# A change to a kernel

A Trainium2 kernel in Tile. Each change is traced through the code before it is run; then its result is given, and at the end why.

## The inputs

From the reference program:

~~~python
kernel_name = 'mk_prb_d2_jaxref_r4_6b225a'
~~~

The reference program's inputs, by name, type and shape:

~~~text
L0_attn_x: float32 [2, 2048, 256]
L0_attn_c_attn_w: float32 [256, 768]
L0_attn_c_attn_b: float32 [768]
L0_attn_c_proj_w: float32 [256, 256]
L0_attn_c_proj_b: float32 [256]
L0_ffn_ln_g: float32 [256]
L0_ffn_ln_b: float32 [256]
L0_ffn_abel_w: float32 [256, 256]
L0_ffn_abel_b: float32 [256]
L0_ffn_gate_w_moe: float32 [256, 8]
L0_ffn_gate_b_moe: float32 [8]
L0_ffn_w1: float32 [8, 256, 1024]
L0_ffn_b1: float32 [8, 1024]
L0_ffn_w2: float32 [8, 1024, 256]
L0_ffn_b2: float32 [8, 256]
L0_ffn_gens: float32 [3, 256, 256]
L0_ffn_mix_w: float32 [512, 1]
L0_ffn_mix_b: float32 [1]
L1_attn_in_proj_w: float32 [1024, 256]
L1_attn_conv_w: float32 [512, 1, 4]
L1_attn_conv_b: float32 [512]
L1_attn_x_proj_w: float32 [48, 512]
L1_attn_dt_proj_w: float32 [512, 16]
L1_attn_dt_proj_b: float32 [512]
L1_attn_A_log: float32 [512, 16]
L1_attn_D: float32 [512]
L1_attn_out_proj_w: float32 [256, 512]
L1_ffn_weight: float32 [256, 256]
L1_ffn_alpha: float32 [1]
L1_ffn_bias: float32 [256]
~~~

## The kernel

This version passes the check below. Parts that the changes do not touch are left out, as marked.

~~~python
import math
from contextlib import ExitStack
import numpy as np
import concourse.bass as bass
import concourse.tile as tile
from concourse import mybir
from concourse.masks import make_identity
from concourse._compat import with_exitstack
F32 = mybir.dt.float32
F32R = mybir.dt.float32r
AF = mybir.ActivationFunctionType
ALU = mybir.AluOpType
AX = mybir.AxisListType
PSUM = bass.MemoryType.PSUM
DRAM = bass.MemoryType.DRAM
P = 128
B = 2
S = 2048
D = 256
NT = B * S // P
TPB = S // P
CH = 512
H = 16
HS = 16
HP = P // 2
NG = 4
E = 8
DF = 1024
NF = DF // P
TOP = 2
SL = 256
MT = (TOP * B * S + E * (SL - 1)) // SL
FULL = TOP * B * S // SL + E // 2 + 1
KT = B * S // SL
DI = 512
NB = DI // P
DS = 16
DC = 4
DR = 16
EPS = 1e-5
BIG = 3.0e38
TERMS = 15
THETA = 2.0
FEW = 4
SQUARINGS = 18
NAN_NORM = 3.925724783138660 * 2.0**17
_COLS = {}
_ROWS = {}
def _place(table, sizes):
    at = 0
    for name, n in sizes:
        table[name] = (at, at + n)
        at += n
    return at
NCOLS = _place(
# ... lines 56 to 69 left out
NROWS = _place(
# ... lines 71 to 85 left out
def tile_model(ctx: ExitStack, tc: tile.TileContext, t, out):
    nc = tc.nc
    const = ctx.enter_context(tc.tile_pool(name="const", bufs=1))
    cols = const.tile([P, NCOLS], F32, name="cols")
    nc.scalar.dma_start(cols, t["cols"])
    rows = const.tile([P, NROWS], F32, name="rows")
    nc.scalar.dma_start(rows, t["rows"].partition_broadcast(P))
    def col(name):
        a, z = _COLS[name]
        return cols[:, a:z]
    def row(name):
        a, z = _ROWS[name]
        return rows[:, a:z]
    ident = const.tile([P, P], F32, name="ident")
    make_identity(nc, ident)
    ones = const.tile([P, P], F32, name="ones")
    nc.gpsimd.memset(ones, 1.0)
    rot = const.tile([P, 2, D], F32, name="rot")
    def rstd_of(pool, mv, n, name):
        r = pool.tile([P, n], F32, tag="rstd", name=name)
        nc.vector.tensor_scalar(r, mv[:, :, 1], EPS, None, ALU.add)
        nc.scalar.activation(r, r, AF.Sqrt)
        nc.vector.reciprocal(r, r)
        return r
    def stats_of(pool, src, n, name):
        st = pool.tile([P, n, 6], F32, tag="st", name=f"st_{name}")
        mv = pool.tile([P, n, 2], F32, tag="mv", name=f"mv_{name}")
        for i in range(n):
            nc.vector.bn_stats(st[:, i, :], src[:, i, :])
            nc.vector.bn_aggr(mv[:, i, :], st[:, i, :])
        return mv
    def normalised(pool, src, mv, r, n, tag, name):
        y = pool.tile([P, n, D], F32, tag=tag, name=name)
        for i in range(n):
            nc.vector.tensor_scalar(
                y[:, i, :], src[:, i, :], mv[:, i, 0:1], r[:, i : i + 1], ALU.subtract, ALU.mult
            )
        return y
    x_tiles = t["x"].rearrange("(n p) d -> p n d", p=P)
    out_tiles = out.rearrange("(n p) d -> p n d", p=P)
    QT = CH // P
    NCH = NT // QT
    keep = ctx.enter_context(tc.tile_pool(name="keep", bufs=1))
    scr = ctx.enter_context(tc.tile_pool(name="scr", bufs=1, space=DRAM))
    sab = keep.tile([P, NT], F32, name="sab")
    rw = keep.tile([P, 2], F32, name="rw")
    with ExitStack() as c0:
        xp = c0.enter_context(tc.tile_pool(name="xp", bufs=1))
        xa = xp.tile([P, NT, D], F32, name="xa")
        stage = c0.enter_context(tc.tile_pool(name="stage", bufs=2))
        xa_d = scr.tile([P, NT, D], F32, name="xa_d")
        n2_d = scr.tile([P, NT, D], F32, name="n2_d")
        ab_d = scr.tile([P, NT, D], F32, name="ab_d")
        x_d = scr.tile([MT * SL, D], F32, name="x_d")
        y_d = scr.tile([MT * SL, D], F32, name="y_d")
        qk_d = scr.tile([2, 2, D, B * S], F32, name="qk_d")
        with tc.tile_pool(name="vs", bufs=1) as vsp, tc.tile_pool(name="qk", bufs=3) as qk:
            stacks = {}
            v = vsp.tile([P, NT, H, HS + 1], F32, name="v")
            nc.gpsimd.memset(v[:, :, :, HS], 1.0)
            with tc.tile_pool(name="pa", bufs=2) as pa, tc.tile_pool(
                name="pa_w", bufs=1
            ) as pa_w, tc.tile_pool(name="pa_ps", bufs=3, space=PSUM) as pa_ps, tc.tile_pool(
                name="pa_pa", bufs=5, space=PSUM
            ) as pa_pa:
# ... lines 151 to 153 left out
                aw = pa_w.tile([P, 2, D + E], F32, name="aw")
                nc.sync.dma_start(aw[:, :, 0:D], t["abel_w"])
                nc.sync.dma_start(aw[:, :, D:], t["gate_w"])
                onesr = pa_w.tile([P, P], F32R, name="onesr_a")
                nc.vector.tensor_copy(onesr, ones)
                ba = parts_row(nc, pa_w, ident, (row("abel_b"), row("gate_b")), "ba")
                wv = pa_w.tile([P, 2, D], F32, name="wv")
                nc.sync.dma_start(wv, t["wv"])
                wd, bd = [], []
                for name in ("q", "k"):
                    ws = pa_w.tile([P, 2, NG, P], F32, tag="ws", name=f"w{name}")
                    nc.sync.dma_start(ws, t[f"w{name}"])
                    wt = pa_w.tile([P, 2, D], F32, name=f"w{name}d")
# ... lines 167 to 171 left out
                    bt = pa_w.tile([P, 2], F32, name=f"b{name}d")
# ... lines 173 to 181 left out
                zero = pa_w.tile([P, 1, D], F32, name="zero")
# ... lines 183 to 185 left out
                lg = keep.tile([P, NT, E], F32, name="lg")
                for c in range(NCH):
# ... lines 188 to 199 left out
                    x1 = pa.tile([P, 2, CH], F32, tag="x1", name=f"x1_{c}")
                    x2 = pa.tile([P, 2, CH], F32, tag="x2", name=f"x2_{c}")
                    for k in range(2):
                        p1 = pa_ps.tile([P, CH], F32, tag="tr", name=f"p1_{c}_{k}")
                        p2 = pa_ps.tile([P, CH], F32, tag="tr", name=f"p2_{c}_{k}")
# ... lines 205 to 218 left out
                    for i, name in enumerate(("q", "k")):
                        for m in range(2):
                            ps = pa_pa.tile([P, CH], F32, tag="ab", name=f"{name}_{c}_{m}")
# ... lines 222 to 229 left out
                            parts = pa.tile([P, 2, CH], F32R, tag="parts", bufs=3, name=f"{name}p_{c}_{m}")
# ... lines 231 to 242 left out
                    for h in range(2):
                        ps = pa_pa.tile([P, 2, D], F32, tag="ab", name=f"v_{c}_{h}")
# ... lines 245 to 261 left out
                    ab = pa.tile([P, QT, D], F32, tag="ab", name=f"ab_{c}")
                    for i in range(QT):
                        ps = pa_pa.tile([P, D + E], F32, tag="ab", name=f"abp_{c}_{i}")
# ... lines 265 to 275 left out
                    am = pa.tile([P, QT, D], F32, tag="am", name=f"am_{c}")
# ... lines 277 to 302 left out
def exponential(tc, t, g, row, ident, ones, pool, ps_pool, tag, out):
    nc = tc.nc
    shape = [P, 2, D]
    def sb(name):
        return pool.tile(shape, F32, tag=f"{name}{g}", bufs=1, name=f"{name}{g}")
    def product(lt, r, name):
        ps = ps_pool.tile(shape, F32, tag=tag, name=f"{name}_{g}")
        for m in range(2):
            for k in range(2):
                nc.tensor.matmul(
                    ps[:, m, :],
                    lhsT=lt[:, k, m * P : (m + 1) * P],
                    rhs=r[:, k, :],
                    start=(k == 0),
                    stop=(k == 1),
                )
        return ps
    def transposed(r, name):
        ps = ps_pool.tile(shape, F32, tag=tag, name=f"{name}_{g}")
        for m in range(2):
            for k in range(2):
                nc.tensor.transpose(
                    ps[:, k, m * P : (m + 1) * P], r[:, m, k * P : (k + 1) * P], ident
                )
        return ps
    a, at = sb("ga"), sb("gat")
# ... lines 329 to 333 left out
    ps = ps_pool.tile(shape, F32, tag=tag, name=f"nrm{g}")
    for k in range(2):
        nc.tensor.matmul(ps[:, 0, :], lhsT=ones, rhs=ab[:, k, :], start=(k == 0), stop=(k == 1))
    norm = pool.tile([P, 1], F32, bufs=1, name=f"norm{g}")
    nc.vector.tensor_reduce(norm, ps[:, 0, :], AX.X, ALU.max)
    on = pool.tile([P, SQUARINGS], F32, bufs=1, name=f"on{g}")
    nc.vector.tensor_scalar(on, row("thr"), norm, None, ALU.is_lt)
    off = pool.tile([P, SQUARINGS], F32, bufs=1, name=f"off{g}")
    nc.vector.tensor_scalar(off, on, -0.5, 1.0, ALU.mult, ALU.add)
    down = pool.tile([P, SQUARINGS], F32, bufs=1, name=f"down{g}")
    nc.vector.tensor_tensor_scan(down, off, off, 1.0, ALU.mult, ALU.bypass)
    scale = down[:, SQUARINGS - 1 : SQUARINGS]
    nc.vector.tensor_scalar(off, on, -1.0, 1.0, ALU.mult, ALU.add)
    fine = pool.tile([P, 2], F32, bufs=1, name=f"fine{g}")
# ... lines 348 to 384 left out
    def squarings(js):
        for j in js:
            nc.scalar.activation(was, r, AF.Copy, scale=off[:, j : j + 1])
            ps = product(rt, r, f"q{j}")
            nc.vector.scalar_tensor_tensor(r, ps, on[:, j : j + 1], was, ALU.mult, ALU.add)
            yield
            nc.scalar.copy(rt, transposed(r, f"rt{j}"))
            yield
    out[g] = (r, rt, on[:, FEW : FEW + 1], squarings)
def rotation(tc, t, row, ident, ones, pool, ps_pool, tag, rot, rw):
    nc = tc.nc
    done = {}
    def woven(going):
        while going:
            for x in list(going):
                if next(x, going) is going:
                    going.remove(x)
                else:
                    yield
    yield from woven([exponential(tc, t, g, row, ident, ones, pool, ps_pool, tag, done) for g in range(3)])
    many = pool.tile([P, 1], F32, name="many")
    nc.vector.tensor_tensor(many, done[0][2], done[1][2], ALU.add)
    nc.vector.tensor_tensor(many, many, done[2][2], ALU.add)
    count = pool.tile([P, 1], mybir.dt.int32, name="count")
# ... lines 409 to 414 left out
        for _ in woven([done[g][3](range(SQUARINGS - 1, FEW - 1, -1)) for g in range(3)]):
# ... lines 416 to 418 left out
    def product(lt, r, name):
        ps = ps_pool.tile([P, 2, D], F32, tag=tag, name=name)
        for m in range(2):
            for k in range(2):
                nc.tensor.matmul(
                    ps[:, m, :],
                    lhsT=lt[:, k, m * P : (m + 1) * P],
                    rhs=r[:, k, :],
                    start=(k == 0),
                    stop=(k == 1),
                )
        return ps
    ps = product(done[1][0], done[0][1], "left_ps")
    left = pool.tile([P, 2, D], F32, tag="g30", bufs=1, name="left")
# ... lines 433 to 436 left out
    turned = pool.tile([P, 2, D], F32, tag="g21", bufs=1, name="turned")
    nc.scalar.copy(turned, product(done[2][0], left, "turned_ps"))
    mw = pool.tile([P, 2], F32, bufs=1, name="mw")
# ... lines 440 to 442 left out
    ps = ps_pool.tile([P, 2], F32, tag=tag, name="rw_ps")
# ... lines 444 to 454 left out
def parts_row(nc, pool, ident, pieces, name, spare=None):
    n = sum(p.shape[-1] for p in pieces)
    pool_t, tags = spare or (pool, (f"{name}_hi", f"{name}_lo"))
    hi = pool_t.tile([P, n], F32R, tag=tags[0], name=f"{name}_hi")
    lo = pool_t.tile([P, n], F32, tag=tags[1], name=f"{name}_lo")
    at = 0
# ... lines 461 to 466 left out
    both = pool.tile([P, n], F32R, name=f"{name}_parts")
    nc.vector.scalar_tensor_tensor(both, hi.bitcast(F32), ident[:, 0:1], lo, ALU.mult, ALU.add)
    return both
def stages():
    return [(b, pr) for b in range(B) for pr in range(H // 2)]
def stacked(nc, pool, qk_d, s):
    b, pr = stages()[s]
    both = []
    for i, name in enumerate(("q", "k")):
        st = pool.tile([P, S], F32R, tag=name, name=f"{name}_{s}")
# ... lines 477 to 485 left out
def attention(tc, t, ident, ones, qk, qk_d, stacks, v, xa, router):
    nc = tc.nc
    NJ = S // CH
    QT = CH // P
    HC = CH // 2
    BF = mybir.dt.bfloat16
    LAG = 22
    with ExitStack() as ctx:
        w = ctx.enter_context(tc.tile_pool(name="at_w", bufs=1))
        vp = ctx.enter_context(tc.tile_pool(name="at_v", bufs=2))
        pp = ctx.enter_context(tc.tile_pool(name="at_p", bufs=4))
        sm = ctx.enter_context(tc.tile_pool(name="at_s", bufs=2))
        rt = ctx.enter_context(tc.tile_pool(name="rt", bufs=1))
        ps_s = ctx.enter_context(tc.tile_pool(name="at_ps", bufs=3, space=PSUM))
        ps_v = ctx.enter_context(tc.tile_pool(name="at_pv", bufs=1, space=PSUM))
        ps_m = ctx.enter_context(tc.tile_pool(name="at_pm", bufs=1, space=PSUM))
        wo = w.tile([P, 2, D], F32, name="wo")
# ... lines 503 to 508 left out
        mask = w.tile([P, P], F32, name="mask")
# ... lines 510 to 519 left out
        zeros = w.tile([P, P], BF, name="zeros")
        nc.gpsimd.memset(zeros, 0.0)
        pv = ps_v.tile([P, HC], F32, name="pv")
# ... lines 523 to 529 left out
        onesr = w.tile([P, P], F32R, name="onesr")
        nc.vector.tensor_copy(onesr, ones)
        places = []
        for i in range(2):
            pl = w.tile([P, P], F32, name=f"place{i}")
            nc.gpsimd.memset(pl, 0.0)
            places.append(pl)
        mine = w.tile([P, QT], F32, name="mine_q")
# ... lines 538 to 540 left out
        mine2 = w.tile([P, QT], F32, name="mine_q2")
# ... lines 542 to 548 left out
        def maxima(s):
            qT, kT = stacks[s]
            for j in range(NJ):
                u = f"{s}_{j}"
                best = sm.tile([P, QT, 2, NJ], F32, tag="best", name=f"best_{u}")
                for i in range(QT):
                    qs = slice(j * CH + i * P, j * CH + (i + 1) * P)
                    for c in range(j + 1):
                        n = CH if c < j else (i + 1) * P
                        ps = ps_s.tile([P, 2, CH], F32, tag="sc", name=f"m_{u}_{i}_{c}")
# ... lines 559 to 574 left out
                        if (i, c) == (QT - 1, j):
                            top = sm.tile([P, QT, 2], F32, tag="top", name=f"top_{u}")
# ... lines 577 to 579 left out
                            hi = sm.tile([P, QT, 2], F32R, tag="hi", name=f"hi_{u}")
# ... lines 581 to 587 left out
                            def turn(u=u, j=j):
                                pt = ps_m.tile([P, P], F32, tag="misc", name=f"mt_{u}")
                                nc.tensor.transpose(pt, places[j % 2], ident)
                                tp = tops[s, j] = sm.tile(
                                    [P, CH], F32R, tag="tops", bufs=5, name=f"tops_{u}"
                                )
                                for q in range(QT):
                                    nc.scalar.activation(
                                        tp[:, q * P : (q + 1) * P], pt, AF.Copy, scale=mine[:, q : q + 1]
                                    )
                            turns.insert(0, turn)
                        yield
        def attend(s, attn):
# ... lines 601 to 616 left out
            def finish(j, raw):
                u = f"{s}_{j}"
                tr = ps_m.tile([P, 2, 2, 2, 32], F32, tag="misc", name=f"tr_{u}")
# ... lines 620 to 623 left out
                inv = sm.tile([P, 2, 2, 2], F32, tag="inv", name=f"inv_{u}")
# ... lines 625 to 635 left out
            def leave(j):
                raw = sm.tile([P, HC], F32, tag="raw", name=f"raw_{s}_{j}")
                nc.scalar.copy(raw, pv)
                turns.append(lambda: finish(j, raw))
            for j in range(NJ):
                if pr == 0:
                    attn[j] = vp.tile([P, QT, D], F32, tag="attn", bufs=4, name=f"attn_{b}_{j}")
                tp = tops.pop((s, j))
                for kb in range(QT * (j + 1)):
                    off = max(0, kb - QT * j) * P
                    ps = ps_s.tile([P, 2, CH], F32, tag="sc", name=f"s_{s}_{j}_{kb}")
                    pt = pp.tile([P, 2, CH], F32, tag="pt", name=f"p_{s}_{j}_{kb}")
# ... lines 648 to 676 left out
        def output(b, j, attn):
            aT = sm.tile([P, 2, CH], F32, tag="aT", bufs=1, name=f"aT_{b}_{j}")
            for k in range(2):
                ps = ps_m.tile([P, CH], F32, tag="misc", name=f"aTp_{b}_{j}_{k}")
# ... lines 681 to 686 left out
            for c in range(2):
                po = ps_m.tile([P, 2, D], F32, tag="misc", name=f"po_{b}_{j}_{c}")
# ... lines 689 to 703 left out
        def first():
            for s in range(n_stages):
                if s + 1 < n_stages and s + 1 not in stacks:
                    stacks[s + 1] = stacked(nc, qk, qk_d, s + 1)
                yield from maxima(s)
        def second():
            for s in range(n_stages):
                yield from attend(s, attn)
        routing = router(rt, ps_m)
        n_units = n_stages * QT * NJ * (NJ + 1) // 2
        one, two = first(), second()
        tiles = (x for tick in range(n_units + LAG) for x in ((two,) if tick >= LAG else ()) + (one,))
        now = ()
        for at, x in enumerate(tiles):
# ... lines 718 to 742 left out
def route(tc, row, ones, lg, n2_d, x_d, keep, stage, gp, ps_m, out):
    nc = tc.nc
    full = [P, NT, E]
    wts = keep.tile([P, TOP, NT], F32, name="wts")
    slots = keep.tile([P, TOP, NT], mybir.dt.int32, name="slots")
    wrow = keep.tile([P, MT], mybir.dt.int32, name="wrow")
    who = keep.tile([P, MT], F32, name="who")
    used = keep.tile([P, 1], mybir.dt.int32, name="used")
    out.extend((lg, wts, slots, wrow, who, used))
    iota = row("iota").unsqueeze(1).to_broadcast(full)
    late = gp.tile([P, E], F32, name="late")
    nc.vector.tensor_scalar(late, row("iota"), float(E), None, ALU.add)
    late = late.unsqueeze(1).to_broadcast(full)
    tri = gp.tile([P, P], F32, name="tri")
# ... lines 757 to 766 left out
    pid = ps_m.tile([P, 1], F32, tag="misc", name="pid")
    nc.tensor.matmul(pid, lhsT=tri, rhs=ones[:, 0:1], start=True, stop=True)
    pid_sb = gp.tile([P, 1], F32, name="pid_sb")
    nc.scalar.copy(pid_sb, pid)
    yield
    tmp = gp.tile(full, F32, name="tmp")
    best, picks = [], []
    for i in range(TOP):
        m = gp.tile([P, NT], F32, name=f"best{i}")
# ... lines 776 to 781 left out
        at = gp.tile([P, NT], F32, name=f"at{i}")
        nc.vector.tensor_reduce(at, tmp, AX.X, ALU.min)
        yield
        pick = gp.tile(full, F32, name=f"pick{i}")
# ... lines 786 to 792 left out
    both = gp.tile(full, F32, name="both")
    nc.vector.tensor_tensor(both, picks[0], picks[1], ALU.add)
    yield
    sums = ps_m.tile([P, 2, NT, E], F32, tag="misc", name="sums")
# ... lines 797 to 804 left out
    sums_sb = gp.tile([P, 2, NT, E], F32, name="sums_sb")
# ... lines 806 to 809 left out
    upto = gp.tile([P, E, NT], F32, name="upto")
# ... lines 811 to 816 left out
    steps = gp.tile([P, KT], F32, name="steps")
# ... lines 818 to 821 left out
    over = gp.tile([P, E, KT], F32, name="over")
# ... lines 823 to 829 left out
    tiles = gp.tile([P, E], F32, name="tiles")
    nc.vector.tensor_reduce(tiles, over, AX.X, ALU.add)
    ends = gp.tile([P, E], F32, name="ends")
    nc.vector.tensor_tensor_scan(ends, ones[:, 0:E], tiles, 0.0, ALU.mult, ALU.add)
    nc.vector.tensor_copy(used, ends[:, E - 1 : E])
    base = gp.tile([P, E], F32, name="base")
# ... lines 836 to 838 left out
    place = gp.tile(full, F32, name="place")
# ... lines 840 to 845 left out
    for i in range(TOP):
        nc.vector.tensor_tensor(tmp, place, picks[i], ALU.mult)
        at = gp.tile([P, NT], F32, name=f"slot{i}")
# ... lines 849 to 853 left out
    def load(n):
        rows = stage.tile([P, D], F32, tag="rows", name=f"rows_{n}")
        nc.sync.dma_start(rows, n2_d[:, n, :])
        coming.append(rows)
# ... lines 858 to 875 left out
    for _ in rest:
        yield
def finish_route(tc, ones, gp, ends, pid_sb, best, wts, wrow, who):
    nc = tc.nc
    num = gp.tile([P, MT], F32, name="num")
    nc.vector.tensor_tensor_scan(num, ones[:, 0:MT], ones[:, 0:MT], 0.0, ALU.mult, ALU.add)
    past = gp.tile([P, MT, E - 1], F32, name="past")
# ... lines 883 to 890 left out
    wr = gp.tile([P, MT], F32, name="wr")
# ... lines 892 to 902 left out
def experts(tc, t, col, row, ident, ones, xa, xa_d, rot, rw, x_d, y_d, routes):
    nc = tc.nc
    wrow, who, used = routes[3:6]
    with ExitStack() as ctx:
        mp = ctx.enter_context(tc.tile_pool(name="mo", bufs=1))
# ... lines 908 to 910 left out
        b1s = mp.tile([P, MT, NF], F32, name="b1s")
        hot = mp.tile([P, MT, E], F32, name="hot")
# ... lines 913 to 918 left out
        b2 = mp.tile([P, D], F32, name="b2")
# ... lines 920 to 922 left out
        b2h = mp.tile([P, D], F32R, name="b2h")
        nc.vector.tensor_copy(b2h, b2)
        nc.vector.tensor_tensor(b2, b2, b2h.bitcast(F32), ALU.subtract)
        mine = mp.tile([P, 3, E], F32, name="mine")
# ... lines 927 to 929 left out
        half = mp.tile([P, 2], F32, name="half")
        nc.vector.tensor_reduce(half, mine[:, 0:2, :], AX.X, ALU.add)
        nc.vector.tensor_scalar(b2, b2, half[:, 1:2], None, ALU.mult)
        b2p = mp.tile([P, D], F32R, name="b2p")
        nc.vector.scalar_tensor_tensor(b2p, b2h.bitcast(F32), half[:, 0:1], b2, ALU.mult, ALU.add)
        b1 = col("b1").rearrange("p (e f) -> p f e", f=NF)
        part = mp.tile([P, MT, E], F32, name="part")
# ... lines 937 to 944 left out
        own = mp.tile([P, MT], F32, name="own")
        nc.vector.tensor_reduce(own, part, AX.X, ALU.add)
        ownr = mp.tile([P, MT], F32R, name="ownr")
        nc.vector.tensor_copy(ownr, own)
        none = mp.tile([P, D], F32, name="none")
# ... lines 950 to 952 left out
        with ExitStack() as c1:
            wp = c1.enter_context(tc.tile_pool(name="mo_w", bufs=3))
            hp = c1.enter_context(tc.tile_pool(name="mo_h", bufs=2))
            ps_x = c1.enter_context(tc.tile_pool(name="mo_px", bufs=2, space=PSUM))
            ps_h = c1.enter_context(tc.tile_pool(name="mo_ph", bufs=3, space=PSUM))
            ps_o = c1.enter_context(tc.tile_pool(name="mo_po", bufs=2, space=PSUM))
            ps_e = c1.enter_context(tc.tile_pool(name="mo_pe", bufs=1, space=PSUM))
            ep = c1.enter_context(tc.tile_pool(name="mo_e", bufs=1))
# ... lines 961 to 963 left out
            def expert_tile(i):
                w1 = wp.tile([P, 2 * DF], F32, tag="w1", name=f"w1_{i}")
                w2 = wp.tile([P, NF * D], F32, tag="w2", name=f"w2_{i}")
# ... lines 967 to 973 left out
                xg = hp.tile([P, 2, D], F32, tag="xg", name=f"xg_{i}")
# ... lines 975 to 977 left out
                px = ps_x.tile([P, 2, SL], F32, tag="x", name=f"px_{i}")
# ... lines 979 to 983 left out
                xT = hp.tile([P, 2, SL], F32, tag="xT", name=f"xT_{i}")
# ... lines 985 to 993 left out
                hT = hp.tile([P, NF, SL], F32, tag="hT", name=f"hT_{i}")
                for f in range(NF):
                    ph = ps_h.tile([P, SL], F32, tag="h", name=f"h_{i}_{f}")
# ... lines 997 to 1007 left out
                po = ps_o.tile([P, 2, D], F32, tag="o", name=f"o_{i}")
# ... lines 1009 to 1024 left out
                yt = hp.tile([P, 2, D], F32, tag="yt", name=f"yt_{i}")
# ... lines 1026 to 1037 left out
def mix_and_state_space(tc, t, col, row, ident, ones, rot, routes, sab, rw, y_d, ab_d, xa_d, out_tiles):
    nc = tc.nc
    NC = S // CH
    QT = CH // P
    NU = NB * DS // 4
    C4 = P // 4
    full = [P, NB, CH]
    with ExitStack() as ctx:
        w = ctx.enter_context(tc.tile_pool(name="ss_w", bufs=1))
        one = ctx.enter_context(tc.tile_pool(name="ss_1", bufs=1))
        two = ctx.enter_context(tc.tile_pool(name="ss_2", bufs=2))
        bcp = ctx.enter_context(tc.tile_pool(name="ss_bc", bufs=4))
        wk = ctx.enter_context(tc.tile_pool(name="ss_k", bufs=1))
        xcp = ctx.enter_context(tc.tile_pool(name="ss_x", bufs=4))
        dr = ctx.enter_context(tc.tile_pool(name="ss_d", bufs=2, space=DRAM))
        ps_y = ctx.enter_context(tc.tile_pool(name="ss_py", bufs=1, space=PSUM))
        ps_u = ctx.enter_context(tc.tile_pool(name="ss_pu", bufs=1, space=PSUM))
        ps_m = ctx.enter_context(tc.tile_pool(name="ss_pm", bufs=2, space=PSUM))
        w_in = w.tile([P, 2, 2 * DI], F32, name="w_in")
        nc.sync.dma_start(w_in, t["in_proj"])
        w_x = w.tile([P, NB, DR + 2 * DS], F32, name="w_x")
        for to, fr in ((0, 0), (DR, DR + DS), (DR + DS, DR)):
            nc.sync.dma_start(w_x[:, :, to : to + DS], t["x_proj"][:, :, fr : fr + DS])
        w_dt = w.tile([DR + 2 * DS, DI], F32, name="w_dt")
# ... lines 1062 to 1066 left out
        w_out = w.tile([P, NB, D], F32, name="w_out")
        nc.sync.dma_start(w_out, t["out_proj"])
        a_neg = w.tile([P, 4, NU], F32, name="a_neg")
# ... lines 1070 to 1078 left out
        sel = w.tile([P, C4], F32, name="sel")
        nc.vector.tensor_reduce(sel, ident.rearrange("p (r c) -> p c r", r=4), AX.X, ALU.add)
        decay = [w.tile(full, F32, name=f"decay{i}") for i in range(2)]
        for x in decay:
            nc.gpsimd.memset(x[:, :, 0:1], 0.0)
        dmat = w.tile([P, NB, P], F32, name="dmat")
        for m in range(NB):
            nc.vector.tensor_scalar(dmat[:, m, :], ident, col("d")[:, m : m + 1], None, ALU.mult)
        taps = w.tile([P, NB * DC, P], F32, name="taps")
# ... lines 1088 to 1090 left out
        onesr = w.tile([P, P], F32R, name="onesr_s")
        nc.vector.tensor_copy(onesr, ones)
        bp = parts_row(nc, w, ident, (row("bias"),), "bias", (one, ("k", "xr")))
        nmb = w.tile([P, 1], F32, name="nmb")
        nc.vector.tensor_scalar(nmb, row("mix_b"), -1.0, None, ALU.mult)
        eps = w.tile([P, 1], F32, name="eps")
        nc.gpsimd.memset(eps, EPS)
        wt = one.tile([P, 2, D], F32, tag="k", name="wt")
        nc.sync.dma_start(wt, t["weight"])
        tern = w.tile([P, 2, D], F32, name="tern")
        nc.scalar.activation(tern, wt, AF.Abs)
        part = w.tile([P, 1], F32, name="part")
        nc.vector.tensor_reduce(part, tern, AX.XY, ALU.add)
        ps = ps_m.tile([P, 1], F32, tag="mm", name="absum")
        nc.tensor.matmul(ps, lhsT=ones, rhs=part, start=True, stop=True)
        lim = w.tile([P, 2], F32, name="lim")
# ... lines 1107 to 1113 left out
        for b in range(B):
            cr = w.tile([P, NU, 4], F32, name=f"carry{b}")
            nc.gpsimd.memset(cr, 0.0)
            carry.append(cr)
            tl = w.tile([P, NB, DC - 1], F32, name=f"tail{b}")
            nc.gpsimd.memset(tl, 0.0)
            tail.append(tl)
        held = []
        def settle(n=0):
            while len(held) > n:
                take, ps = held.pop(0)
                take(ps)
        def mm(name, shape=(P, CH)):
            settle(1)
            return ps_m.tile(list(shape), F32, tag="mm", name=name)
        def issued(ps, take):
            settle(0)
            held.append((take, ps))
        def project(m, xnT, name):
            ps = mm(name)
            for k in range(2):
                nc.tensor.matmul(
                    ps,
                    lhsT=w_in[:, k, m * P : (m + 1) * P],
                    rhs=xnT[:, k, :],
                    start=(k == 0),
                    stop=(k == 1),
                )
            return ps
        def mix(at):
# ... lines 1144 to 1146 left out
            ys = one.tile([P, TOP, QT, D], F32, tag="ys", name=f"ys_{u}")
# ... lines 1148 to 1164 left out
            ab = one.tile([P, QT, D], F32, tag="k", name=f"ab_{u}")
            nc.sync.dma_start(ab, ab_d[:, n0 : n0 + QT, :])
            xc = m_["xc"] = xcp.tile([P, QT, D], F32, tag="xc", name=f"xc_{u}")
# ... lines 1168 to 1190 left out
            g = one.tile([P, 2, QT], F32, tag="g", bufs=2, name=f"g_{u}")
            def sigmoid(ps):
                nc.scalar.activation(g[:, 0, :], ps, AF.Exp, scale=-1.0, bias=nmb)
                nc.scalar.activation(g[:, 1, :], g[:, 0, :], AF.Identity, bias=1.0)
                nc.vector.reciprocal(g[:, 0, :], g[:, 1, :])
                nc.scalar.activation(g[:, 1, :], g[:, 0, :], AF.Identity, scale=-1.0, bias=1.0)
# ... lines 1197 to 1207 left out
                def add(ps, h=h):
                    for i in range(2):
                        n = 2 * h + i
                        nc.vector.scalar_tensor_tensor(
                            xc[:, n, :], ps[:, i, :], g[:, 0, n : n + 1], xc[:, n, :], ALU.mult, ALU.add
                        )
# ... lines 1214 to 1221 left out
            mv = one.tile([P, QT, 2], F32, tag="mv", bufs=2, name=f"mv3_{u}")
            st = one.tile([P, QT, 6], F32, tag="st", bufs=2, name=f"st3_{u}")
# ... lines 1224 to 1227 left out
            r = one.tile([P, 2, QT], F32, tag="r", bufs=3, name=f"r3_{u}")
# ... lines 1229 to 1231 left out
            nm = one.tile([P, QT], F32, tag="nm", bufs=3, name=f"nm3_{u}")
            nc.gpsimd.tensor_tensor(nm, mv[:, :, 0], r[:, 1, :], ALU.mult)
            yield
            n3 = one.tile([P, QT, D], F32, tag="k", name=f"n3_{u}")
# ... lines 1236 to 1240 left out
            xnT = m_["xnT"] = two.tile([P, 2, CH], F32, tag="xnT", bufs=3, name=f"xnT_{u}")
# ... lines 1242 to 1251 left out
        def ahead(at):
# ... lines 1253 to 1256 left out
            xr = one.tile([P, NB, CH + DC - 1], F32, tag="xr", name=f"xr_{u}")
# ... lines 1258 to 1266 left out
            xs = m_["xs"] = two.tile(full, F32, tag="xs", name=f"xs_{u}")
            for m in range(NB):
# ... lines 1269 to 1277 left out
                issued(
                    ps,
                    lambda ps, m=m: nc.scalar.activation(
                        xs[:, m, :], ps, AF.Identity, bias=col("conv_b")[:, m : m + 1]
                    ),
                )
                yield
            settle()
            nc.scalar.activation(xs, xs, AF.Silu)
            yield
            ps = mm(f"xp_{u}", (DR + 2 * DS, CH))
            for m in range(NB):
                nc.tensor.matmul(
                    ps, lhsT=w_x[:, m, :], rhs=xs[:, m, :], start=(m == 0), stop=(m == NB - 1)
                )
            xp = m_["xp"] = two.tile([DR + 2 * DS, CH], F32, tag="xp", name=f"xp_sb_{u}")
            c_d = m_["c_d"] = dr.tile([DS, CH], F32, tag="c_d", name=f"c_d_{u}")
            def out_of(ps):
                nc.scalar.copy(xp, ps)
                nc.sync.dma_start(c_d, xp[DR : DR + DS, :])
            issued(ps, out_of)
            yield
            settle()
            dt = one.tile(full, F32, tag="dt", name=f"dt_{u}")
            for m in range(NB):
                ps = mm(f"dt_{u}_{m}")
                nc.tensor.matmul(
                    ps, lhsT=w_dt[0:DR, m * P : (m + 1) * P], rhs=xp[0:DR, :], start=True, stop=True
                )
                issued(
                    ps,
                    lambda ps, m=m: nc.scalar.activation(
                        dt[:, m, :], ps, AF.Identity, bias=col("dt_b")[:, m : m + 1]
                    ),
                )
                yield
            settle()
            s1 = one.tile(full, F32, tag="xr", name=f"s1_{u}")
            nc.scalar.activation(s1, dt, AF.Abs)
            yield
            nc.scalar.activation(s1, s1, AF.Exp, scale=-1.0)
            yield
            nc.vector.scalar_tensor_tensor(dt, dt, 0.0, s1, ALU.max, ALU.add)
            yield
            nc.scalar.activation(s1, s1, AF.Identity, bias=1.0)
            yield
            nc.vector.scalar_tensor_tensor(dt, s1, 1.0, dt, ALU.subtract, ALU.subtract)
            yield
            nc.scalar.activation(s1, s1, AF.Ln)
            yield
            dd_d = m_["dd_d"] = dr.tile([NB, C4, 2, 4, CH], F32, tag="dd_d", name=f"dd_d_{u}")
            def spill(i, x):
                for q in range(4):
                    nc.sync.dma_start(
                        dd_d[:, :, i, q, :].rearrange("m h c -> h m c"), x[C4 * q : C4 * (q + 1), :, :]
                    )
            nc.gpsimd.tensor_tensor(dt, s1, dt, ALU.subtract)
            spill(0, dt)
            yield
            nc.gpsimd.tensor_tensor(s1, dt, xs, ALU.mult)
            spill(1, s1)
            yield
        def gated(at, ms):
            m_ = of[at]
            nc.gpsimd.tensor_tensor(m_["zs"][:, ms, :], m_["xs"][:, ms, :], m_["zs"][:, ms, :], ALU.mult)
        def leave(at):
            (c, b), m_ = units[at], of[at]
            n0 = (b * NC + c) * QT
            xnT, zs, xc = m_["xnT"], m_["zs"], m_["xc"]
            for h in range(2):
                ps = mm(f"out_{b}_{c}_{h}", (P, 2, D))
                for i in range(2):
                    ts = slice((2 * h + i) * P, (2 * h + i + 1) * P)
                    for k in range(2):
                        nc.tensor.matmul(
                            ps[:, i, :], lhsT=xnT[:, k, ts], rhs=tern[:, k, :], start=(k == 0), stop=False
                        )
                    nc.tensor.matmul(ps[:, i, :], lhsT=onesr, rhs=bp, start=False, stop=False)
                    for m in range(NB):
                        nc.tensor.matmul(
# ... lines 1358 to 1371 left out
        def behind(at):
# ... lines 1373 to 1386 left out
            zs = m_["zs"] = one.tile(full, F32, tag="zs", name=f"zs_{b}_{c}")
            for m in range(NB):
                issued(
                    project(NB + m, m_["xnT"], f"z_{b}_{c}_{m}"),
                    lambda ps, m=m: nc.scalar.copy(zs[:, m, :], ps),
                )
                yield
            settle()
            nc.scalar.activation(zs, zs, AF.Silu)
            yield
        units = [(c, b) for c in range(NC) for b in range(B)]
        of = [{} for _ in units]
        places = {}
        kinds = (
            [(0, 2), (1, 1), (2, 0), (2, 3), (3, 2), (4, 0), (5, 0), (5, 2), (6, 0), (6, 2)]
            + [(7, 0), (7, 2), (8, 1), (8, 2), (9, 1), (9, 2), (10, 0), (11, 0)],
# ... lines 1403 to 1408 left out
        for kind, where in enumerate(kinds):
            for p in where:
                places.setdefault(p, []).append(kind)
        def spread(at, m):
            dd = two.tile([P, 2, 4, CH], F32, tag="dd", name=f"dd_{at}_{m}")
            for r in range(4):
                nc.sync.dma_start(dd[C4 * r : C4 * (r + 1)], of[at]["dd_d"][m])
            of[at]["dd", m] = dd
        def c_rows(at, g):
            cc = bcp.tile([P, 1, CH], F32, tag="cc", name=f"cc_{at}_{g}")
            for r in range(4):
                nc.sync.dma_start(
                    cc[C4 * r : C4 * (r + 1), 0, :], of[at]["c_d"][4 * g + r].partition_broadcast(C4)
                )
            of[at]["cc", g] = cc
        def first(at, m):
            m_ = of[at]
            a0 = one.tile([P, 4, 4], F32, tag="a0", bufs=2, name=f"a0_{at}_{m}")
            nc.gpsimd.tensor_tensor(
                a0,
                a_neg[:, :, 4 * m : 4 * m + 4].rearrange("p q g -> p g q"),
                m_["dd", m][:, 0, :, 0].unsqueeze(1).to_broadcast([P, 4, 4]),
                ALU.mult,
            )
            yield
            nc.scalar.activation(a0, a0, AF.Exp)
            yield
            c0 = one.tile([P, 4, 4], F32, tag="c0", bufs=2, name=f"c0_{at}_{m}")
            nc.gpsimd.tensor_tensor(c0, a0, carry[units[at][1]][:, 4 * m : 4 * m + 4, :], ALU.mult)
            m_["c0", m] = c0
            yield
        NG = len(units) * NU
        def decays(G, q):
            if G < NG:
                at, n = divmod(G, NU)
                nc.scalar.activation(
                    decay[G % 2][:, q, 1:],
                    of[at]["dd", n // 4][:, 0, q, 1:],
                    AF.Exp,
                    scale=a_neg[:, q, n : n + 1],
                )
        def spread_b(G):
            if G < NG:
                at, n = divmod(G, NU)
                bb = of[at]["bb", n] = ps_u.tile([P, 1, CH], F32, tag="bb", name=f"bb_{at}_{n}")
                nc.tensor.matmul(
                    bb[:, 0, :],
                    lhsT=w_dt[DR + DS :, (n % 4) * P : (n % 4 + 1) * P],
                    rhs=of[at]["xp"][DR + DS :, :],
                    start=True,
                    stop=True,
                )
        def product(G):
            if G < NG:
                at, n = divmod(G, NU)
                uh = of[at]["uh", n] = ps_u.tile(full, F32, tag="uh", name=f"uh_{at}_{n}")
                nc.vector.tensor_tensor(
                    uh, of[at]["dd", n // 4][:, 1], of[at]["bb", n].to_broadcast(full), ALU.mult
                )
        def summed(G):
# ... lines 1469 to 1473 left out
            if g == 0:
                of[at]["y"] = ps_y.tile([P, CH], F32, tag="y", name=f"y_{at}_{m}")
                nc.tensor.matmul(
                    of[at]["y"], lhsT=dmat[:, m, :], rhs=of[at]["xs"][:, m, :], start=True, stop=False
                )
            for q in range(4):
                nc.tensor.matmul(
                    of[at]["y"][C4 * q : C4 * (q + 1), :],
                    lhsT=sel,
                    rhs=hh[:, q, :],
                    start=False,
                    stop=(g == 3),
                    tile_position=(0, C4 * q),
                )
        def taken(G):
            if G >= 0 and G % 4 == 3:
                at, n = divmod(G, NU)
                nc.scalar.copy(of[at]["xs"][:, n // 4, :], of[at]["y"])
        ctx.enter_context(tc.manual_schedule())
        mixes = [mix(at) for at in range(len(units))]
        aheads = [ahead(at) for at in range(len(units))]
        for _ in mixes[0]:
            pass
        for _ in aheads[0]:
            next(mixes[1], None)
        for _ in mixes[1]:
            pass
        spread(0, 0)
        for g in range(4):
            c_rows(0, g)
        for _ in range(CH // P * TOP + TOP):
            next(mixes[2], None)
        for _ in range(NB):
            next(aheads[1], None)
        for _ in first(0, 0):
            pass
        for q in range(4):
            decays(0, q)
# ... lines 1512 to 1514 left out
        def steps(at, n, q):
            for kind in places.get((n, q), ()):
                next(flows[kind], None)
        starts = nothing
        for G in range(NG):
            at, n = divmod(G, NU)
            (c, b), m_ = units[at], of[at]
            m, g = divmod(n, 4)
            more = at + 1 < len(units)
            if n == 0:
                flows = [
                    aheads[at + 1] if more else nothing,
                    behind(at),
                    mixes[at + 2] if at + 2 < len(units) else nothing,
                    mixes[at + 3] if at + 3 < len(units) else nothing,
                    aheads[at + 2] if at + 2 < len(units) else nothing,
                ]
            if g == 0 and m + 1 < NB:
                spread(at, m + 1)
            if more and n == 12:
                spread(at + 1, 0)
            if more and m == NB - 1:
                c_rows(at + 1, g)
            if g == 2:
                starts = first(at, m + 1) if m + 1 < NB else first(at + 1, 0) if more else nothing
            spread_b(G + 1)
            for q in range(2):
                decays(G + 1, q)
            if g >= 2:
                next(starts, None)
            steps(at, n, 0)
            uh = m_["uh", n]
            nc.vector.tensor_tensor(uh[:, :, 0], uh[:, :, 0], m_["c0", m][:, g, :], ALU.add)
            hh = m_["hh", n] = wk.tile(full, F32, tag="hh", bufs=3, name=f"hh_{at}_{n}")
            nc.vector.tensor_tensor_scan(
# ... lines 1550 to 1576 left out
        for _ in leave(len(units) - 1):
            pass
def _blocks(a):
    k, m = a.shape
    return np.ascontiguousarray(a.reshape(k // P, P, m).transpose(1, 0, 2))
def _columns(v):
    return np.ascontiguousarray(v.reshape(-1, P).T)
def _layout(i):
# ... lines 1585 to 1587 left out
    qkv, qkv_b = f["L0_attn_c_attn_w"], f["L0_attn_c_attn_b"]
    def spread(w):
        o = np.zeros((w.shape[0], NG, NG, 32), dt)
        o[..., :HS] = w.reshape(-1, NG, NG, HS)
        return o.reshape(-1, NG * P)
# ... lines 1593 to 1638 left out
def kernel(**inputs):
# ... lines 1640 to 1643 left out
    t = {
        n: nc.dram_tensor(f"in_{n}", a.shape, mybir.dt.from_np(a.dtype), kind="ExternalInput").ap()
        for n, a in arrays.items()
    }
    out = nc.dram_tensor("out_x", (B * S, D), F32, kind="ExternalOutput").ap()
# ... lines 1649 to 1653 left out
~~~

## The check

Each version is built for the chip and then run in the instruction-level simulator with its race detector on. The run must end, and the outputs must be finite and agree with the reference within bounds. A version can fail by a data race, a semaphore race, a deadlock, NaN or inf, wrong values, a read of memory that it has not written, or a refusal by the build. The simulator fills memory that was never written with NaN and refuses most reads of bytes that still belong to an earlier tile. Tile gives a tile its slot at its first write; tiles of one tag take their slots in the order in which the code first writes them, while other ready work may be reordered; a deadlock over slots is found when the kernel is built.

## Change 1, to the kernel above

~~~diff
--- before.py
+++ after.py
@@ -1299,7 +1299,42 @@
             yield
             settle()
             dt = one.tile(full, F32, tag="dt", name=f"dt_{u}")
-            for m in range(NB):
+            if at == 0:
+                s0 = one.tile([P, CH], F32, tag="xr", name="s0")
+                v = dt[:, 0, :]
+                ps = mm("dt_0")
+                nc.tensor.matmul(ps, lhsT=w_dt[0:DR, 0:P], rhs=xp[0:DR, :], start=True, stop=True)
+                nc.scalar.activation(v, ps, AF.Identity, bias=col("dt_b")[:, 0:1])
+                nc.scalar.activation(s0, v, AF.Abs)
+                nc.scalar.activation(s0, s0, AF.Exp, scale=-1.0)
+                nc.vector.scalar_tensor_tensor(v, v, 0.0, s0, ALU.max, ALU.add)
+                nc.scalar.activation(s0, s0, AF.Identity, bias=1.0)
+                nc.vector.scalar_tensor_tensor(v, s0, 1.0, v, ALU.subtract, ALU.subtract)
+                nc.scalar.activation(s0, s0, AF.Ln)
+                nc.vector.tensor_tensor(v, s0, v, ALU.subtract)
+                nc.vector.tensor_tensor(s0, v, xs[:, 0, :], ALU.mult)
+                yield
+                settle()
+                dd = m_["dd", 0] = two.tile([P, 2, 4, CH], F32, tag="dd", name="dd_0_0")
+                over = one.tile([P, 4, P], F32, tag="zs", name="over")
+                for q in range(4):
+                    nc.vector.tensor_copy(
+                        over[:, q, :].rearrange("p (r c) -> p r c", r=4),
+                        ident[:, C4 * q : C4 * (q + 1)].unsqueeze(1).to_broadcast([P, 4, C4]),
+                    )
+                for q in range(4):
+                    for i, x in enumerate((v, s0)):
+                        ps = mm(f"over_{q}_{i}")
+                        nc.tensor.matmul(ps, lhsT=over[:, q, :], rhs=x, start=True, stop=True)
+                        issued(
+                            ps,
+                            lambda ps, q=q, i=i: (nc.vector.tensor_copy if i else nc.scalar.copy)(
+                                dd[:, i, q, :], ps
+                            ),
+                        )
+                settle()
+                yield
+            for m in range(1 if at == 0 else 0, NB):
                 ps = mm(f"dt_{u}_{m}")
                 nc.tensor.matmul(
                     ps, lhsT=w_dt[0:DR, m * P : (m + 1) * P], rhs=xp[0:DR, :], start=True, stop=True
@@ -1313,6 +1348,8 @@
                 yield
             settle()
             s1 = one.tile(full, F32, tag="xr", name=f"s1_{u}")
+            if at == 0:
+                s1, dt, xs = s1[:, 1:], dt[:, 1:], xs[:, 1:]
             nc.scalar.activation(s1, dt, AF.Abs)
             yield
             nc.scalar.activation(s1, s1, AF.Exp, scale=-1.0)
@@ -1329,7 +1366,8 @@
             def spill(i, x):
                 for q in range(4):
                     nc.sync.dma_start(
-                        dd_d[:, :, i, q, :].rearrange("m h c -> h m c"), x[C4 * q : C4 * (q + 1), :, :]
+                        dd_d[NB - x.shape[1] :, :, i, q, :].rearrange("m h c -> h m c"),
+                        x[C4 * q : C4 * (q + 1), :, :],
                     )
             nc.gpsimd.tensor_tensor(dt, s1, dt, ALU.subtract)
             spill(0, dt)
@@ -1406,9 +1444,22 @@
             [(n, q) for n in range(8, 12) for q in (0, 2)] + [(12, 3), (13, 3)],
             [(14, 1), (14, 3), (15, 1), (15, 3)],
         )
-        for kind, where in enumerate(kinds):
-            for p in where:
-                places.setdefault(p, []).append(kind)
+        kinds0 = (
+            [(3, 0), (3, 1), (3, 2), (3, 3), (4, 0), (4, 2), (5, 0), (5, 2), (6, 0), (6, 2), (7, 0)]
+            + [(7, 1), (7, 2), (7, 3), (8, 0), (8, 2), (9, 1), (9, 2), (10, 1), (10, 2), (11, 0), (12, 0)],
+            kinds[1],
+            [(6, 2), (7, 0), (7, 2), (8, 0), (9, 0), (9, 2), (10, 0), (10, 3), (11, 1), (11, 2)]
+            + [(12, 2), (12, 3), (13, 1), (13, 3)],
+            [(n, q) for n in range(10, 14) for q in (1, 3)] + [(14, 2), (15, 0)],
+            kinds[4],
+            [(n, q) for n in range(2, 6) for q in (0, 2)] + [(5, 3), (6, 1)],
+            [(0, 0)] * 3 + [(0, 1)] * 5 + [(0, 2), (0, 2), (0, 3)],
+            [(1, 0), (1, 1), (1, 2), (1, 3), (2, 0), (2, 1), (2, 1), (2, 2), (2, 2), (2, 3)],
+        )
+        for first_chunk, ks in ((True, kinds0), (False, kinds)):
+            for kind, where in enumerate(ks):
+                for n, q in where:
+                    places.setdefault((first_chunk, n, q), []).append(kind)
         def spread(at, m):
             dd = two.tile([P, 2, 4, CH], F32, tag="dd", name=f"dd_{at}_{m}")
             for r in range(4):
@@ -1494,17 +1545,15 @@
         aheads = [ahead(at) for at in range(len(units))]
         for _ in mixes[0]:
             pass
-        for _ in aheads[0]:
-            next(mixes[1], None)
-        for _ in mixes[1]:
-            pass
-        spread(0, 0)
+        for _ in range(2 * NB + 2):
+            next(aheads[0])
+            next(mixes[1])
         for g in range(4):
             c_rows(0, g)
-        for _ in range(CH // P * TOP + TOP):
-            next(mixes[2], None)
-        for _ in range(NB):
-            next(aheads[1], None)
+        next(aheads[0])
+        for _ in range(4):
+            next(mixes[1])
+        next(aheads[0])
         for _ in first(0, 0):
             pass
         for q in range(4):
@@ -1513,7 +1562,7 @@
         product(0)
         nothing = iter(())
         def steps(at, n, q):
-            for kind in places.get((n, q), ()):
+            for kind in places.get((at == 0, n, q), ()):
                 next(flows[kind], None)
         starts = nothing
         for G in range(NG):
@@ -1529,9 +1578,11 @@
                     mixes[at + 3] if at + 3 < len(units) else nothing,
                     aheads[at + 2] if at + 2 < len(units) else nothing,
                 ]
-            if g == 0 and m + 1 < NB:
+                if at == 0:
+                    flows += [mixes[2], aheads[0], mixes[1]]
+            if n == (1 if G < 4 else 4 * m) and m + 1 < NB:
                 spread(at, m + 1)
-            if more and n == 12:
+            if more and n == (12 if at else 13):
                 spread(at + 1, 0)
             if more and m == NB - 1:
                 c_rows(at + 1, g)
~~~

### Trace

**1. Hunks in order.**
- Hunk 1: in `ahead`, for `at == 0`, block m = 0 of softplus runs early. It adds `s0` (tag `xr`), `over` (tag `zs`), `dd_0_0` (tag `dd`) and PSUM tiles of tag `mm`; the dt loop then starts at m = 1.
- Hunk 2: slices `s1`, `dt` and `xs` to `[:, 1:]` for unit 0.
- Hunk 3: `spill` writes `dd_d[NB - x.shape[1] :]`.
- Hunk 4: adds `kinds0` and keys `places` by first unit.
- Hunk 5: the prologue stops at ten steps of `aheads[0]` and `mixes[1]`, drops `spread(0, 0)`, and keeps `c_rows(0, g)` before the later steps.
- Hunks 6 and 7: `steps` uses the new key; three flows are added; `spread` moves to n = 1 for G < 4 and to n = 13 for unit 0.

**2. `s0` math and operands.** `v = dt[:, 0, :]` gets Identity plus bias, `s0 = exp(-|v|)`, `v = max(v,0) + s0`, then `s0 + 1`, then `v = (s0 - 1) - v = -max`, `s0 = ln(1+e)`, `v = s0 - v`. That is softplus, the sequence the other blocks use. `s0` is then `v * xs[:, 0, :]`. The Silu of `xs` was issued two steps earlier. Vector reads SBUF only, and ScalarE reads the one PSUM tile. The operands are legal.

**3. Does `over` reproduce the DRAM spread?** `spill` stores rows 32q+h of x under `[m, h, i, q]`, and `spread` puts them at partition 32r+h. In `over[:, q, :]`, column 32r+c holds `ident[:, 32q+c]`, so the matmul gives `out[32r+c] = x[32q+c]`. The layout agrees for q = 0 and for q = 3. The output is `[128, 512]` fp32, one 2 KiB bank, with `start=True`.

**4. Slots of one-buffer tags.** Under `manual_schedule`, program order is the written order. `s0` follows `xr_0`, whose last readers are the conv matmuls issued before Silu. `s1_0` follows `s0`, whose last readers are the `over` matmuls, settled before the dt loop. `over` is the first printed `zs` user, and its last read is also before `behind(0)` can start. `dd_0_0` takes one of two slots and `dd(0,1)` the other. At n = 4, `spread(0, 2)` wants the slot of `dd_0_0`, whose readers are blocks 0 to 3. The lookahead of `product` is in left-out lines, but the call point at n = 4 is unchanged.

**5. PSUM tag `mm`, two buffers.** `mm("dt_0")` is consumed immediately. In the `over` loop `mm` calls `settle(1)` and `issued` calls `settle(0)`, so at most one product is held while the next is written. The lambda binds q and i. `dd` is a closure name assigned once. No third live tile arises.

**6. The slices of hunk 2.** The lambdas over `dt` and `xs` are late-bound. `settle()` precedes the reassignment, so none is pending. `m_["xs"]` still holds the whole tile. In `spill`, `x.shape[1]` is 3, giving `dd_d[1:]`, shape `(3, 32, 512)`, against `[32, 3, 512]` after the rearrange. Block 0 of `dd_d_0` stays unwritten. Its only reader was `spread(0, 0)`, which was removed, and `m_["dd", 0]` serves instead.

**7. Counts in `kinds0`.** Printed yields of `ahead` are conv 4, Silu 1, `xp` 1, dt 4, six activations and vector steps, and two spills: 18. The old prologue spent NB = 4 before its 18 entries, so four hidden yields give 22. Unit 0 has 24: two new ones, with dt down to three, makes 4+4+1+1+2+3+6+2 = 23. The prologue uses 10+1+1 = 12 and the flow gives 11, which is 23. All eleven lie at n = 0, so both spills precede `spread(0, 1)` at n = 1. `aheads[1]` gets 22 entries, the last at (12, 0), before `spread(1, 0)` at n = 13. Its `xr_1` starts at (3, 0), after `s1_0` is finished.

**8. Mixes.** `mixes[1]` receives 10+4+10 = 24 and `mixes[2]` receives 10+14 = 24. `mixes[1]` ends at (2, 3), one block before `aheads[1]` needs `xnT`. The ys and k tags depend on left-out lines of `mix`.

**9. `c_rows(0, g)`: who writes `c_d`, and when?** Its reader is `of[at]["c_d"][4 * g + r].partition_broadcast(C4)`. The only printed writer is `nc.sync.dma_start(c_d, xp[DR : DR + DS, :])`, inside `out_of`. `out_of` is not run where it stands: `issued(ps, out_of)` runs `settle(0)`, then `held.append((take, ps))`, and a `yield` follows. The `settle()` that runs it is after that yield.

**10. The ten trips by hand.** Steps 1 to 4 are the hidden projections and 5 to 8 the conv. Step 9 is Silu. Step 10 makes `xp` and `c_d`, holds `out_of` and yields. So after `range(2 * NB + 2)` the list is `held = [(out_of, ps)]`, unless the tenth `next(mixes[1])` settles it. `c_rows` follows at once, and only afterwards does `next(aheads[0])` reach `settle()`. In the old code `aheads[0]` was exhausted first, so the writer always preceded.

**11. Can the tenth mix step close it?** Ten is `CH // P * TOP + TOP`, eight plus two, which fits gathers into `ys` and one combining step per choice. The printed PSUM users of `mix` come after `g`. Lines 1148 to 1164 and 1168 to 1190 are left out, so a call of `mm` or `issued` there cannot be excluded. A single held entry survives `settle(1)`; only `issued` or `settle()` would flush it. No printed line does.

**12. Consequence.** Without that flush, sixteen DMAs read `c_d_0` before any write of it in program order. So the read meets memory with no contents. No dependency can repair it, since Tile orders accesses as written. Units after the first are safe: `c_rows(at + 1, g)` starts at n = 12, and `aheads[1]` passes its settle long before.

**13. First use of `dd_0_0`.** `first(0, 0)` and `decays(0, q)` come after the twelfth step, which ends with `settle()`. All eight slices are written by then. This closes.

**14. Weighing.** The arithmetic, counts and slots hold. The one open place is `c_rows(0, g)` ahead of the held `out_of`; on the printed lines it reads DRAM not yet written, on every schedule. A hidden `issued` in the tenth mix step would turn this into a pass. The forecast is a read of never-written memory, with real doubt.

Verdict before the run: it reads memory that it has not written, or goes out of bounds (chance of passing: 45 in 100).

### Result

The version produced NaN or inf.

~~~text
NonfiniteError: c_d_0_0_17819 has 16384 nan elements, 100%
~~~

## Trying a fix

Steps 9 to 12 found this fault. `c_d_0_0` is unit 0's `c_d`; 16384 elements, 100%, fit one `c_rows` DMA: a `CH` row of 512 broadcast to `C4` = 32 partitions. The held `out_of` must run first, so `c_rows(0, g)` belongs after the eleventh `next(aheads[0])`.

~~~diff
--- before.py
+++ after.py
@@ -1549,7 +1549,7 @@
             next(aheads[0])
             next(mixes[1])
+        next(aheads[0])
         for g in range(4):
             c_rows(0, g)
-        next(aheads[0])
         for _ in range(4):
             next(mixes[1])
~~~

The eleventh step of `aheads[0]` begins with `settle()`, which runs `out_of` and writes all of `c_d` before the sixteen reads are issued. The four `cc` tiles still precede their readers, and no yield count changes. `c_rows(at + 1, g)` already follows its writer. The risk left is a second fault in the interleaved mixes, likely over tags `ys` or `k`, whose lines are partly left out, or in the count of steps. The patch itself adds little. Chance of passing: 85 in 100.

The patched version passed the check.

The run confirms that emitting `out_of` before the reads removes the NaN; the patched version was not run on a chip. The patch cures the fault and keeps the early block 0. It gives up only issuing the sixteen reads ahead of the eleventh step's work. A `settle()` before the `c_rows` loop would be another place. That the `cc` tiles "still precede their readers" rests on left-out lines; the pass bears it out.

## Why change 1 failed

Tile orders accesses as the code writes them, so a read needs its write emitted before it, and by the stated check memory never written holds NaN. Before the change, `for _ in aheads[0]:` exhausted the generator ahead of `c_rows`, so the queued callback had run. A chip would be harmed too (not run): the DMA would load whatever that DRAM held, and unit 0's C rows would be wrong.

The trace in hindsight. Steps 9, 10 and 12 decided it. The forecast cause is right; it surfaced as NaN in the data read, not as a refused read.

Step 7 is false in "Unit 0 has 24": the sum beside it, 4+4+1+1+2+3+6+2, gives 23, and 12 prologue steps plus 11 entries consume 23.

Step 11 rested on left-out lines of `mix`; the result settles that nothing in the tenth mix step flushed `held`. The hidden four yields in step 7, the `product` lookahead in step 4 and the `ys` and `k` tags in step 8 also lean on unseen lines; the patched version keeps all of them and passes, so no second fault showed.

To carry over. When a change stops a generator partway and its writes are deferred through a held callback, check for each read placed after the stop whether the call that runs the callback, not the line that queues it, has already been reached.
